# A change to a kernel

A Trainium2 kernel in raw Bass. Each change is traced through the code before it is run; then its result is given, and at the end why.

## The inputs

The reference program's inputs, by name, type and shape:

~~~text
L0_attn_x: float32 [16, 256, 128]
L0_attn_w_qkv: float32 [128, 384]
L0_attn_b_qkv: float32 [384]
L0_attn_w_out: float32 [128, 128]
L0_attn_b_out: float32 [128]
L0_attn_w1_rpe: float32 [1, 32]
L0_attn_b1_rpe: float32 [32]
L0_attn_w2_rpe: float32 [32, 16]
L0_attn_b2_rpe: float32 [16]
L0_ffn_router_weight: float32 [8, 128]
L0_ffn_router_bias: float32 [8]
L0_ffn_gate_up_proj: float32 [8, 128, 512]
L0_ffn_gate_up_bias: float32 [8, 512]
L0_ffn_down_proj: float32 [8, 256, 128]
L0_ffn_down_bias: float32 [8, 128]
L1_attn_qk_w: float32 [128, 256]
L1_attn_qk_b: float32 [256]
L1_attn_v_w: float32 [128, 128]
L1_attn_cproj_w: float32 [128, 128]
L1_attn_resid_gain: float32 [1, 16, 1, 1]
L1_attn_skip_gain: float32 [1, 16, 1, 1]
L1_attn_centre_gain: float32 [1, 16, 1, 1]
L1_ffn_W: float32 [128, 128]
L1_ffn_b: float32 [128]
L1_ffn_V_r: float32 [128, 32]
L1_ffn_C: float32 [128, 32]
~~~

## The kernel

This version passes the check below. Parts that the changes do not touch are left out, as marked.

~~~python
from contextlib import ExitStack
import concourse.bass as bass
from concourse import mybir
ALU = mybir.AluOpType
ACT = mybir.ActivationFunctionType
F32 = mybir.dt.float32
BF16 = mybir.dt.bfloat16
U32 = mybir.dt.uint32
I32 = mybir.dt.int32
AX = mybir.AxisListType
P = 128
B, T, D = 16, 256, 128
H, HD = 16, 8
Q4 = 4
NT = B * T // P
E, I = 8, 256
TOPK = 2
G = 8
# ... lines 19 to 25 left out
EPS = 1e-5
QSCALE = float(HD) ** -0.5
NEG = -1.0e30
PARTS = 3
# ... lines 30 to 33 left out
MROW = 96
REL = 512
TAB = 384
C_EYE, C_MA, C_MB = 0, P, 2 * P
# ... lines 38 to 48 left out
class Step:
# ... lines 50 to 57 left out
    def buf(self, d=0):
        return (self.k + d) % self.period
class Shared:
    pass
def build(nc, x_in, w_qkv, b_qkv, w_out, b_out, w1_rpe, b1_rpe, w2_rpe, b2_rpe, router_w, router_b,
          gu_w, gu_b, down_w, down_b, qk_w, qk_b, v_w, cproj_w, resid, skip, centre, f_w, f_b, f_v, f_c,
          consts, rel, out):
    with ExitStack() as ctx:
        def sb(name, shape, dt=F32):
            return ctx.enter_context(nc.sbuf_tensor(name, shape, dt))
        def sem(name):
            return ctx.enter_context(nc.semaphore(name))
        v = Shared()
        v.sem = sem
# ... lines 72 to 76 left out
        v.ps = ctx.enter_context(nc.psum_tensor("ps", [P, 8, 512], F32))
        v.x = sb("x", [P, NT, D])
        v.rows = sb("rows", [P, NT, D + 2])
        v.gate = v.rows[:, :, 0:D]
        v.xnT = sb("xnT", [P, NT * P])
        v.probs = sb("probs", [P, 8, 1024])
        v.qs = sb("qs", [P, 3, H, T], BF16)
        v.ks = sb("ks", [P, 3, H, T], BF16)
# ... lines 85 to 87 left out
        v.nothing = sb("nothing", [P, 2 * H])
# ... lines 89 to 91 left out
        v.cst = sb("cst", [P, C_ALL])
        v.eyeb = sb("eyeb", [P, P], BF16)
        v.maskA = sb("maskA", [P, P], BF16)
        v.maskB = sb("maskB", [P, P], BF16)
        v.wqk0 = sb("wqk0", [P, 2, P])
# ... lines 97 to 102 left out
        v.bo = sb("bo", [P, D])
        v.onesT = sb("onesT", [P, T])
        v.cols = sb("cols", [P, 8])
        v.rwT = sb("rwT", [P, E])
# ... lines 107 to 118 left out
        v.mx = sb("mx", [P, 3, 2, H])
# ... lines 120 to 127 left out
        v.stat = sb("stat", [P, 4, NT])
# ... lines 129 to 135 left out
        v.mv = v.probs[:, 6, 6 * NT:8 * NT].rearrange("p (k t n) -> p k t n", k=4, n=2)
# ... lines 137 to 145 left out
        first = attention(nc, v, 0, setup(nc, v))
# ... lines 147 to 153 left out
def setup(nc, v):
    sem = v.sem
    ps, cst, x, gate, xnT = v.ps, v.cst, v.x, v.gate, v.xnT
    at = [0]
# ... lines 158 to 193 left out
    router_mm, router_cp = sem("su_router_mm"), sem("su_router_cp")
# ... lines 195 to 197 left out
    ln, rs, shift, norm = sem("su_ln"), sem("su_rs"), sem("su_shift"), sem("su_norm")
# ... lines 199 to 204 left out
    def small_weights(dve):
        dve.wait_ge(small_mm, 1)
        nc.vector.tensor_scalar(v.cols[:, 0:1], ps[:, 2, 0:1], QSCALE, None, ALU.mult).then_inc(small_cp, 1)
        nc.vector.tensor_copy(v.cols[:, 1:3], ps[:, 2, 1:3]).then_inc(small_cp, 1)
        nc.vector.tensor_scalar(v.cols[:, 3:4], ps[:, 2, 3:4], QSCALE, None, ALU.mult).then_inc(small_cp, 1)
# ... lines 210 to 213 left out
        nc.vector.tensor_copy(bvb, v.cols[:, 2:3].broadcast_to([P, P])).then_inc(small_cp, 1)
    def small_results(dve):
        dve.wait_ge(small_mm, 2)
        nc.vector.tensor_copy(v.bo[:], ps[:, 3, 0:P]).then_inc(small_cp, 1)
# ... lines 218 to 220 left out
        nc.vector.tensor_scalar(v.gub[:, 2:4, :], rows_e[:, 2:4], 1.0, None, ALU.add).then_inc(small_cp, 1)
    def routing(dve, meanwhile):
        L, cand, one1, L2, one2, both, ew = (rt[:, k] for k in range(7))
        m1, m2, rk, gap = (small[:, NT * k:NT * k + NT] for k in range(4))
        cnt, tiles, ends = (small[:, 4 * NT + E * k:4 * NT + E * k + E] for k in range(3))
        rank = cst[:, C_RANK:C_RANK + E].unsqueeze(1).broadcast_to([P, NT, E])
        steps = [0]
        def step(ins):
            ins.then_inc(ro, 1)
# ... lines 230 to 239 left out
        dve.wait_ge(lg, G)
# ... lines 241 to 245 left out
        nc.vector.tensor_tensor(both, one1, one2, ALU.add).then_inc(chosen, 1)
        nc.vector.tensor_tensor(ew, L, wide(m1), ALU.subtract).then_inc(chosen, 1)
        nc.vector.tensor_tensor(gap, m2, m1, ALU.subtract).then_inc(chosen, 1)
# ... lines 249 to 265 left out
        for k, hot in enumerate((one1, one2)):
# ... lines 267 to 269 left out
            step(nc.vector.tensor_scalar(v.rowid[:, k, :], cst[:, C_ROWS:C_SPARE], float(k * B * T), None, ALU.add))
        own = one1.rearrange("p t e -> p (t e)")[0:1, 0:SLOT_TILES]
        step(nc.vector.tensor_scalar(own, cst[0:1, C_TILES + NT:C_ROWS], ends[0:1, 0:1], None, ALU.is_ge))
        for e in range(1, E - 1):
            step(nc.vector.scalar_tensor_tensor(own, cst[0:1, C_TILES + NT:C_ROWS], ends[0:1, e:e + 1], own,
                                                ALU.is_ge, ALU.add))
        step(nc.vector.tensor_copy(v.owner[:], own))
        dve.wait_ge(ex, 2)
        step(nc.vector.tensor_reduce(m2, ew, AX.X, ALU.add))
        step(nc.vector.reciprocal(v.wt[:, 0, :], m2))
        step(nc.vector.tensor_tensor(v.wt[:, 1, :], v.wt[:, 0, :], gap, ALU.mult))
        assert steps[0] == ROUTED
    def sync(sp):
# ... lines 283 to 285 left out
        sp.dma_start(cst[:, :], v.consts[:, :]).then_inc(c_load, 16)
# ... lines 287 to 320 left out
        sp.dma_start(v.slots_in[:, :].rearrange("(t p) d -> p t d", p=P),
                     zero.unsqueeze(1).broadcast_to([P, SLOT_TILES, D + 2])).then_inc(slots_zero, 16)
# ... lines 323 to 326 left out
        for i, src in enumerate((v.bias_r, v.bias_f)):
# ... lines 328 to 336 left out
    def gpsimd(pool, rests):
        for buf in range(3):
            nc.gpsimd.memset(v.qs[:, buf].bitcast(F32), 0.0).then_inc(zeroed, 1)
            nc.gpsimd.memset(v.ks[:, buf].bitcast(F32), 0.0).then_inc(zeroed, 1)
        nc.gpsimd.memset(v.vpad[:], 0.0).then_inc(zeroed, 1)
        nc.gpsimd.memset(v.nothing[:], 0.0).then_inc(zeroed, 1)
        pool.wait_ge(zeroed, 8)
        nc.gpsimd.memset(v.vpad[:].rearrange("p b c (i w) -> p (b c i) w", w=32)[:, :, HD:2 * HD], 1.0
                         ).then_inc(zeroed, 1)
        pool.wait_ge(zeroed, 9)
        nc.gpsimd.memset(v.ks[MROW:P].rearrange("p b h t -> p (b h t)").bitcast(F32), PAIR_OF_MINUS_ONES).then_inc(zeroed, 1)
        pool.wait_ge(zeroed, 10)
        rests()
        pool.wait_ge(slots_zero, 16)
        pool.wait_ge(ro, ROUTED)
    def vector(dve):
        nc.vector.memset(v.eps[:], EPS).then_inc(ln, 1)
# ... lines 354 to 359 left out
        layernorm_moments(nc, dve, v, ln, x_load, 0)
        layernorm_shift(nc, dve, v, rs, shift, 0)
        layernorm_moments(nc, dve, v, ln, x_load, 1)
        dve.wait_ge(r_load, 16 * R_LOADS)
        nc.vector.tensor_scalar(hid[0:RPE, :], relb, rpc[:, 0:1], rpc[:, 1:2], ALU.mult, ALU.add).then_inc(hidden, 1)
        layernorm_shift(nc, dve, v, rs, shift, 1)
# ... lines 366 to 369 left out
        layernorm_moments(nc, dve, v, ln, x_load, 2)
        dve.wait_ge(c_load, 16 * 3)
        nc.vector.tensor_copy(v.eyeb[:], eye).then_inc(copied, 1)
        nc.vector.tensor_copy(v.maskA[:], cst[:, C_MA:C_MA + P]).then_inc(copied, 1)
        layernorm_shift(nc, dve, v, rs, shift, 2)
        layernorm_moments(nc, dve, v, ln, x_load, 3)
        nc.vector.tensor_copy(v.maskB[:], cst[:, C_MB:C_MB + P]).then_inc(copied, 1)
        nc.vector.tensor_copy(flipb, flip).then_inc(copied, 1)
        layernorm_shift(nc, dve, v, rs, shift, 3)
# ... lines 379 to 382 left out
        for src, dst in ((wqkv, v.wqk0), (wqk, v.wqk1)):
# ... lines 384 to 391 left out
        nc.vector.tensor_copy(rowsp[:, 5, :].rearrange("p (h d) -> p h d", d=HD),
                              gains[0:1, 1, :].unsqueeze(2).broadcast_to([1, H, HD])).then_inc(copied, 1)
        nc.vector.tensor_scalar(rowsp[:, 6, :].rearrange("p (h d) -> p h d", d=HD),
                                gains[0:1, 2, :].unsqueeze(2).broadcast_to([1, H, HD]), -1.0, None, ALU.mult
                                ).then_inc(copied, 1)
        nc.vector.tensor_copy(v.wv0[:], wqkv[:, 2 * P:3 * P]).then_inc(copied, 1)
        nc.vector.tensor_tensor(v.wvs[:].rearrange("p (h d) -> p h d", d=HD),
                                v.wv1[:].rearrange("p (h d) -> p h d", d=HD),
                                gains[:, 0, :].unsqueeze(2).broadcast_to([P, H, HD]), ALU.mult).then_inc(copied, 1)
        dve.wait_ge(eb_load, 48)
        for c in range(PARTS):
            nc.vector.tensor_copy(b3[:, c, :], blast).then_inc(eb_parts, 1)
            if c < PARTS - 1:
                dve.wait_ge(eb_parts, 2 * c + 2)
                nc.vector.tensor_tensor(blast, blast, b3[:, c, :], ALU.subtract).then_inc(eb_parts, 1)
                dve.wait_ge(eb_parts, 2 * c + 3)
# ... lines 408 to 423 stand in the diff
        parts_one()
        parts_two()
        for k in range(2 * NB):
            act.wait_ge(tab_mm, k + 1)
            n = k % NB
            nc.scalar.activation(tabs[k // NB][:, 512 * n:512 * n + 512], ps[:, 4 + k % 3, :], ACT.Copy).then_inc(tab_cp, 1)
# ... lines 430 to 435 left out
    def tensor(pe, projections):
# ... lines 437 to 442 left out
        def small_columns():
            pe.wait_ge(copied, 5 + 4 + 13)
            for k in range(7):
                nc.tensor.matmul(ps[:, 2, k:k + 1], rowsp[:, k, :], v.ones[0:1, 0:1], start=True, stop=True)
            nc.tensor.matmul(ps[0:RANK, 2, 128:256], fv, eye, start=True, stop=True)
            nc.tensor.matmul(ps[0:RANK, 2, 256:384], fc, eye, start=True, stop=True)
            pe.wait_ge(eb_load, 48)
# ... lines 450 to 456 stand in the diff
                    pe.wait_ge(trc, g - 1)
                pe.wait_ge(norm, 4 * g + 4)
                for c in range(4):
                    mm = nc.tensor.transpose(ps[:, 4 + g % 2, P * c:P * c + P], gate[:, 4 * g + c, :], eye)
# ... lines 461 to 466 stand in the diff
                mm.then_inc(lg, 1)
            if g == 2:
                pe.wait_ge(copied, 5)
                pe.wait_ge(hidden, 6)
                for k in range(2):
                    nc.tensor.matmul(ps[0:H, k, :], w2p, hid[:, REL * k:REL * k + REL], start=True, stop=True).then_inc(bias_mm, 1)
# ... lines 473 to 475 left out
        for k in range(2 * NB):
# ... lines 477 to 486 left out
            if k == 3:
                pe.wait_ge(chosen, 1)
                both = rt[:, 5].rearrange("p t e -> p (t e)")
                nc.tensor.matmul(ps[:, 0, 0:NT * E], cst[:, C_BEFORE:C_BEFORE + P], both, start=True, stop=True)
# ... lines 491 to 494 left out
def layernorm_moments(nc, dve, v, ln, x_load, k):
    dve.wait_ge(x_load[k // 2], 16)
    for c in range(8):
        nc.vector.bn_stats(v.bst[:, k, c, :], v.x[:, 8 * k + c, :]).then_inc(ln, 1)
    dve.wait_ge(ln, 1 + 16 * k + 8)
    for c in range(8):
        nc.vector.bn_aggr(v.mv[:, k, c, :], v.bst[:, k, c, :]).then_inc(ln, 1)
def layernorm_shift(nc, dve, v, rs, shift, k):
    r, m = v.stat[:, 2, 8 * k:8 * k + 8], v.stat[:, 3, 8 * k:8 * k + 8]
    dve.wait_ge(rs, k + 1)
    nc.vector.reciprocal(r, r).then_inc(shift, 1)
    dve.wait_ge(shift, 2 * k + 1)
    nc.vector.scalar_tensor_tensor(m, v.mv[:, k, :, 0], -1.0, r, ALU.mult, ALU.mult).then_inc(shift, 1)
def layernorm_root(nc, act, v, ln, rs, k):
    act.wait_ge(ln, 1 + 16 * (k + 1))
    nc.scalar.activation(v.stat[:, 2, 8 * k:8 * k + 8], v.mv[:, k, :, 1], ACT.Sqrt, bias=v.eps[:, 0:1]).then_inc(rs, 1)
def layernorm_apply(nc, act, v, shift, norm, g):
    act.wait_ge(shift, 2 * (g // 2 + 1))
    for t in range(4 * g, 4 * g + 4):
        nc.scalar.activation(v.gate[:, t, :], v.x[:, t, :], ACT.Identity, bias=v.stat[:, 3, t:t + 1],
                             scale=v.stat[:, 2, t:t + 1]).then_inc(norm, 1)
def pipeline(eng, body, first, loop, rounds, last, period, count, between=None):
    for k in range(first, loop):
# ... lines 518 to 525 left out
def experts(nc, v, before):
    sem = v.sem
    ps, cst, wgu, wdn, biases = v.ps, v.cst, v.wgu, v.wdn, v.biases
    eye = cst[:, C_EYE:C_EYE + P]
    at = [0]
    def take(n):
        at[0] += n
        return v.probs[:].rearrange("p a b -> p (a b)")[:, at[0] - n:at[0]]
# ... lines 534 to 559 left out
    def stored(eng, s, d):
        eng.wait_ge(y_store[s.buf(d) % 4], 16 * (2 * s.turn(d) + s.buf(d) // 4 + 1))
    def sync(sp):
        def body(s):
            if s.has(1):
                b = s.buf(1)
# ... lines 566 to 575 left out
    def tensor(pe):
        held = {}
        def body(s):
            if s.has(1):
                b = s.buf(1)
# ... lines 581 to 584 left out
            if s.has():
                b = s.buf() % 2
# ... lines 587 to 590 left out
                for c in range(4):
                    mm = nc.tensor.matmul(ps[:, b, P * c:P * c + P], stage[:, b, P * c:P * c + P], xgT[:, b, :],
                                          start=True, stop=True)
                mm.then_inc(gu_full, 1)
            if s.has(-2):
                e2 = owner(pe, nc.tensor, held, s, -2)
                b = s.buf(-2) % 2
# ... lines 598 to 610 left out
    def scalar(act):
        held = {}
        def body(s):
            if s.has(1):
                b = s.buf(1) % 2
# ... lines 616 to 619 left out
                nc.scalar.activation(xgT[:, b, :], ps[:, 2 + b, 0:P], ACT.Copy).then_inc(x_evac, 1)
                nc.scalar.activation(stage[:, b, :], wgu[:, bass.ds(e1, 1), :].rearrange("p a n -> p (a n)"), ACT.Copy
                                     ).then_inc(staged, 1)
            if s.has():
                b = s.buf() % 2
# ... lines 625 to 628 left out
            if s.has(-2):
                b = s.buf(-2)
# ... lines 631 to 634 left out
                nc.scalar.activation(yo[:, b % 4, :], ps[:, 4 + b % 2, 0:D], ACT.Copy, scale=share[:, b:b + 1]
# ... lines 636 to 639 left out
    def vector(dve):
        held = {}
        def body(s):
            if s.has():
                b = s.buf() % 2
# ... lines 645 to 649 left out
                for c in range(4):
                    dst = (gt if c < 2 else up)[:, b, P * (c % 2):P * (c % 2) + P]
                    nc.vector.tensor_scalar(dst, ps[:, b, P * c:P * c + P], v.gub[:, c, bass.ds(e, 1)],
                                            LIMIT if c < 2 else LIMIT + 1.0, ALU.add, ALU.min).then_inc(clipped, 1)
            if s.has(-1):
                b = s.buf(-1) % 2
# ... lines 656 to 659 left out
                nc.vector.scalar_tensor_tensor(ac[:, b, :], up[:, b, :], 1.0 - LIMIT, gl[:, b, :], ALU.max, ALU.mult
# ... lines 661 to 663 left out
                b = s.buf(-1)
                nc.vector.tensor_tensor(rows[:, b:b + 1], xg[:, b, D:D + 1], cst[:, C_SPARE + b:C_SPARE + b + 1], ALU.max
# ... lines 666 to 668 left out
    def gpsimd(pool):
        def body(s):
            if s.has(-3):
                pool.wait_ge(y_evac, s.n(-3) + 1)
                pool.wait_ge(row_done, s.n(-3) + 1)
            if s.has(-1):
                b = s.buf(-1)
                pool.wait_ge(x_full, s.n(-1) + 1)
                nc.gpsimd.tensor_tensor(share[:, b:b + 1], xg[:, b, D + 1:D + 2], v.nothing[:, 0:1], ALU.add
                                        ).then_inc(weighed, 1)
            if s.has(-3):
                b = s.buf(-3)
                nc.gpsimd.indirect_dma_start(v.mixed[:, :], bass.IndirectOffsetOnAxis(ap=rows[:, b:b + 1], axis=0),
                                             yo[:, b % 4, :], None).then_inc(y_store[b % 4], 16)
        before[1](pool)
        run(pool, body)
    return sync, gpsimd, vector, scalar, tensor
def middle(nc, v, before):
    sem = v.sem
    ps, gate, x, xnT, cst, stat = v.ps, v.gate, v.x, v.xnT, v.cst, v.stat
    eye = cst[:, C_EYE:C_EYE + P]
    fb = v.biases[:, E * P:BIASES * P]
    flat = v.probs[:].rearrange("p a b -> p (a b)")
    ys = flat[:, 0:4096].rearrange("p (g k n) -> p g k n", g=4, k=TOPK)
    bst = flat[:, 4096:4144].rearrange("p (g t k) -> p g t k", g=2, t=4)
    mv = flat[:, 4144:4176].rearrange("p (g t k) -> p g t k", g=4, t=4)
    got = [sem(f"mi_loaded{i}") for i in range(4)]
    cleared = sem("mi_stacks_cleared")
    mix, s1 = sem("mi_mix"), sem("mi_silu")
# ... lines 698 to 705 stand in the diff
    def four(a):
        return a.rearrange("p (t d) -> p t d", d=D)
    def sync(sp):
        before[0](sp)
        for g in range(G):
            if g >= 4:
                sp.wait_ge(res, RES * (g - 4) + 1)
            for k in range(TOPK):
# ... lines 714 to 720 stand in the diff
        pool.wait_ge(halved, 1)
        def mixture(g):
# ... lines 723 to 759 stand in the diff
            for c in range(4):
# ... lines 761 to 788 stand in the diff
        def ffn_silu(g):
            act.wait_ge(fm, g + 1)
# ... lines 791 to 806 stand in the diff
        def turn(g):
            pe.wait_ge(nrm, 4 * (g + 1))
            if g >= 3:
                pe.wait_ge(trc, g - 2)
            for c in range(4):
                mm = nc.tensor.transpose(ps[:, g % 3, P * c:P * c + P], gate[:, 4 * g + c, :], eye)
            mm.then_inc(tr, 1)
        def product(g):
# ... lines 815 to 817 left out
            nc.tensor.matmul(ps[:, 3 + g % 4, :], v.onesb[:], fb.unsqueeze(1).broadcast_to([P, 4, D]),
                             start=True, stop=False, skip_group_check=True)
            for c in range(4):
                t = 4 * g + c
                o = ps[:, 3 + g % 4, D * c:D * c + D]
                mm = nc.tensor.matmul(o, xnT[:, P * t:P * t + P], v.feff[:], start=False, stop=True,
                                      skip_group_check=True)
            mm.then_inc(fm, 1)
        for g in range(G + 1):
            if g < G:
# ... lines 828 to 834 stand in the diff
    return sync, gpsimd, vector, scalar, tensor
class Units:
    def __init__(self, count, lead):
        self.count = count
        self.order = [("A", j) for j in range(lead)]
        for j in range(count - lead):
            self.order += [("B", j), ("A", j + lead)]
        self.order += [("B", j) for j in range(count - lead, count)]
    def exists(self, k, kind):
        return 0 <= (k if kind == "A" else k - 1) < B
    def slot(self, k, pos):
# ... lines 846 to 855 left out
def attention(nc, v, layer, ahead_of=None):
    U = Units(8, 4) if layer == 0 else Units(6, 3)
    NU = U.count
    ps, x, gate, xnT, probs, qs, ks = v.ps, v.x, v.gate, v.xnT, v.probs, v.qs, v.ks
    vpad, cols, xb, cum, ev, raw, rec = v.vpad, v.cols, v.xb, v.cum, v.ev, v.raw, v.rec
    qkf, qkr, qk3, mx, mres, m3, mT = v.qkf, v.qkr, v.qk3, v.mx, v.mres, v.m3, v.mT
    rden, on, yt, eyeb, maskA, maskB = v.rden, v.on, v.yt, v.eyeb, v.maskA, v.maskB
    wqk, wo = (v.wqk0, v.wo0) if layer == 0 else (v.wqk1, v.wo1)
    bq, bk = (0, 1) if layer == 0 else (3, 4)
# ... lines 865 to 870 stand in the diff
    used = {"A": sem("a_used"), "B": sem("b_used")}
    exp_done = sem("exp_done") if layer == 0 else used["B"]
    pv_done = sem("pv_done")
    if layer == 0:
        taken, biased = sem("b_taken"), sem("b_biased")
    qk_full, v_full = sem("qk_full"), sem("v_full")
# ... lines 877 to 879 left out
    s1_done, r1_done, s2_done, s3_done = sem("s1"), sem("r1"), sem("s2"), sem("s3")
# ... lines 881 to 891 left out
    else:
        e_full, e_evac, shaped = sem("e_full"), sem("e_evac"), sem("shaped")
        masked = sem("masked")
        fin_done = sem("fin")
        out_st = sem("out_st")
    STACK_DMAS = 2
    first = Step(-2, 0, 3, B)
# ... lines 899 to 909 left out
    MISC = ["QK", "V", "E", "Y", "M"] if layer else ["QK", "V", "Y", "M"]
# ... lines 911 to 915 left out
    def misc_free(eng, s, use):
        at = MISC.index(use)
        for back in range(0, -3, -1):
            for m in reversed(MISC[:at] if back == 0 else MISC):
# ... lines 920 to 922 left out
    def heads_of(kind, j):
        if layer == 0:
            return range(4 * (j // 2), 4 * (j // 2) + 4), j % 2, T
        if j < 4:
            return range(4 * j, 4 * j + 4), (1 if kind == "A" else 0), T
        return range(8 * (j - 4), 8 * (j - 4) + 8), (0 if kind == "A" else 1), P
    def apart(k):
        return ASIDE if k >= HELP else ()
    def freed(s, d, j):
        m, aside = s.n(d), apart(s.k + d)
        if not aside:
            return used["B"], NU * (m - 1) + j + 1
        if j in aside:
            return taken, len(aside) * (m - HELP) + aside.index(j) + 1
        before = sum(i not in aside for i in range(j))
        return used["B"], NU * (HELP - 1) + (NU - len(aside)) * (m - HELP) + before + 1
# ... lines 939 to 944 left out
    def sync(sp):
        def ahead(*counts):
            return [c if isinstance(c, int) else sp.snap(sp.to_reg(c)) for c in counts]
        def stacks(s):
            b = s.buf(1)
            stored, scored = ahead(16 * PART_DMAS * (s.n(1) + 1), NU * (s.n(-2) + 1))
# ... lines 951 to 956 stand in the diff
        def parts(s, c):
            b = s.buf(2)
            (done,) = ahead(s.n(2) + 1)
            sp.wait_ge((s1_done, s2_done, s3_done)[c], done)
            for a in range(2):
                sp.dma_start(v.parts_d[b, a, PART_ROWS[a][c]].rearrange("r p t -> p r t"),
                             qk3[:, a, c, :].unsqueeze(1).broadcast_to([P, PARTS - c, T])
# ... lines 964 to 988 left out
        def inverses_in(s):
            (written,) = ahead(16 * (s.n(INV) + 1))
            sp.wait_ge(rec_st, written)
            sp.dma_start(rden[:], v.rec_d[:, :].unsqueeze(1).broadcast_to([H, HD, T])).then_inc(rec_ld, 16)
        def maxima(s):
            b = s.buf()
            (turned,) = ahead(s.n() + 1)
            sp.wait_ge(mt_evac, turned)
            sp.dma_start(qs[MROW:MROW + PARTS, b].rearrange("c h (u p) -> c (h u) p", p=P), mT[:]
# ... lines 998 to 1027 left out
                    inverses_in(s)
                if s.has(2):
                    parts(s, 2)
                if s.has(-2):
                    sums_in(s)
                if s.has():
                    maxima(s)
# ... lines 1035 to 1042 stand in the diff
            sp.wait_ge(v.b_zero, 1)
            sp.dma_start(v.biases[0:PARTS, :], v.bias3_d[:].rearrange("c r n -> c (r n)")).then_inc(v.b_load, 16)
            sp.wait_ge(pv_done, NU * B)
            def division(k):
                if k == 6:
                    sums_in(last)
                    outputs_in(last)
# ... lines 1050 to 1055 left out
    def rest_one(eng, ops, s):
        eng.wait_ge(s1_done, s.n(2) + 1)
        ops.tensor_tensor(qkr[:], qkf[:], qk3[:, :, 0, :], ALU.subtract).then_inc(r1_done, 1)
    def rest_two(eng, ops, s):
        eng.wait_ge(s2_done, s.n(2) + 1)
        ops.tensor_tensor(qk3[:, :, 2, :], qkr[:], qk3[:, :, 1, :], ALU.subtract).then_inc(s3_done, 1)
    def parts_gpsimd(pool, s):
        m = mx[:, s.buf()].rearrange("p t h -> p h t")
        nothing = v.nothing[:].rearrange("p (h t) -> p h t", t=2)
        n = 4 * s.n()
        pool.wait_ge(used["A"], NU * (s.n() + 1))
        pool.wait_ge(mt_full, s.n(-1) + 1)
        nc.gpsimd.tensor_tensor(m3[:, 0], m, nothing, ALU.add).then_inc(max_parts, 1)
        pool.wait_ge(max_parts, n + 1)
        nc.gpsimd.tensor_tensor(mres[:], m, m3[:, 0], ALU.subtract).then_inc(max_parts, 1)
        pool.wait_ge(max_parts, n + 2)
        nc.gpsimd.tensor_tensor(m3[:, 1], mres[:], nothing, ALU.add).then_inc(max_parts, 1)
        pool.wait_ge(max_parts, n + 3)
        nc.gpsimd.tensor_tensor(m3[:, 2], mres[:], m3[:, 1], ALU.subtract).then_inc(max_parts, 1)
    def bias_aside(pool, s, n, j):
        heads, c, _ = heads_of("B", j)
# ... lines 1077 to 1079 left out
        nc.gpsimd.tensor_tensor(p, p, v.tabB[:, heads[0]:heads[0] + 4, off:off + T], ALU.add).then_inc(biased, 1)
    def gpsimd(pool):
        def rests():
            rest_one(pool, nc.gpsimd, first)
            rest_two(pool, nc.gpsimd, first)
        if layer == 0:
            ahead_of[1](pool, rests)
            for k in range(TOPK):
                if k:
                    pool.wait_ge(sorted_in, 16 * NT)
                nc.gpsimd.tensor_copy(v.rows[:, :, D:D + 1], v.rowid[:, k].unsqueeze(2)).then_inc(labelled, 1)
                nc.gpsimd.tensor_copy(v.rows[:, :, D + 1:D + 2], v.wt[:, k].unsqueeze(2)).then_inc(labelled, 1)
# ... lines 1092 to 1101 left out
        def scale(s):
# ... lines 1103 to 1106 left out
            nc.gpsimd.tensor_tensor(on[:], raw[:], rden[:], ALU.mult).then_inc(on_done, 1)
        def running_mean(s):
            pool.wait_ge(e_evac, 2 * (s.n(DIV) + 1))
            nc.gpsimd.tensor_tensor(cum[:], cum[:], v.share, ALU.mult).then_inc(shaped, 1)
            pool.wait_ge(shaped, 2 * s.n(DIV) + 1)
            nc.gpsimd.tensor_tensor(on[:], on[:], cum[:], ALU.add).then_inc(shaped, 1)
        def residual(s):
            y = yt[:].rearrange("p (c d) -> p c d", c=2)
            pool.wait_ge(y_evac, s.n(DIV) + 1)
            nc.gpsimd.tensor_tensor(y, x[:, bass.ds(s.n(DIV) * 2, 2), :], y, ALU.add).then_inc(fin_done, 1)
        def second_body(s):
            if s.has(DIV):
                scale(s)
            if s.has():
                tokens(s)
            if s.has(2):
                rest_one(pool, nc.gpsimd, s)
                rest_two(pool, nc.gpsimd, s)
            if s.has(DIV):
                running_mean(s)
            if s.has():
                parts_gpsimd(pool, s)
            if s.has(DIV):
                residual(s)
        def body(s):
            if s.has() and s.k >= HELP:
                tokens(s)
            if s.has(2) and (layer or s.k >= HELP):
                rest_one(pool, nc.gpsimd, s)
            for n, j in enumerate(apart(s.k)):
                if n == 1 and s.has(2):
                    rest_two(pool, nc.gpsimd, s)
                if n == 2 and s.has():
                    parts_gpsimd(pool, s)
                if s.has(-1):
                    bias_aside(pool, s, n, j)
# ... lines 1143 to 1156 stand in the diff
        def add_bias(s, j, slot):
            heads, c, _ = heads_of("B", j)
            off = P * (1 - c)
            dve.wait_ge(full["B"], NU * s.n(-1) + j + 1)
            if s.has(-2):
                dve.wait_ge(pv_done, NU * s.n(-2) + j + 1)
            nc.vector.tensor_tensor(probs[:, j, :].rearrange("p (h n) -> p h n", n=T),
                                    ring[:, slot].rearrange("p (h n) -> p h n", n=T),
                                    v.tabB[:, heads[0]:heads[0] + 4, off:off + T], ALU.add).then_inc(used["B"], 1)
# ... lines 1166 to 1168 left out
        def scale(s):
# ... lines 1170 to 1173 left out
            nc.vector.tensor_tensor(on[:], raw[:], rden[:], ALU.mult).then_inc(on_done, 1)
        def add_shape(s):
# ... lines 1176 to 1178 left out
            nc.vector.tensor_tensor_scan(cum[:], v.onesT[:], misc[:, 0:T], 0.0, ALU.mult, ALU.add).then_inc(e_evac, 1)
            dve.wait_ge(on_done, s.n(DIV) + 1)
            nc.vector.scalar_tensor_tensor(on[:], misc[:, 0:T], cols[:, 5:6], on[:], ALU.mult, ALU.add
                                           ).then_inc(e_evac, 1)
        def causal(s, j, slot):
            dve.wait_ge(full["B"], NU * s.n(-1) + j + 1)
            diagonal = ring[:, slot].rearrange("p (h n) -> p h n", n=T)[:, :, 0:P]
            nc.vector.tensor_tensor(diagonal, diagonal, maskB[:].unsqueeze(1).broadcast_to([P, 4, P]), ALU.add
                                    ).then_inc(masked, 1)
        def maximum_parts(s):
            m = mx[:, s.buf()].rearrange("p t h -> p h t")
            n = 4 * s.n()
            dve.wait_ge(used["A"], NU * (s.n() + 1))
# ... lines 1192 to 1195 left out
            nc.vector.tensor_tensor(mres[:], m, m3[:, 0], ALU.subtract).then_inc(max_parts, 1)
# ... lines 1197 to 1199 left out
            nc.vector.tensor_tensor(m3[:, 2], mres[:], m3[:, 1], ALU.subtract).then_inc(max_parts, 1)
        def project(s):
# ... lines 1202 to 1204 left out
            g = gate[:, bass.ds(s.n(DIV) * 2, 2), :]
            if layer == 0:
                if s.k == 3:
                    dve.wait_ge(sorted_in, 16 * TOPK * NT)
                nc.vector.tensor_tensor(g, o, v.bo[:].unsqueeze(1).broadcast_to([P, 2, D]), ALU.add).then_inc(y_evac, 1)
            else:
                if s.has(DIV - 1):
                    dve.wait_ge(out_st, 16 * (s.n(DIV - 1) + 1))
                nc.vector.tensor_tensor(y, o, g, ALU.mult).then_inc(y_evac, 1)
        def body(s):
            for pos, (kind, j) in enumerate(U.order):
                if pos == SCALE and s.has(DIV):
                    scale(s)
                if layer and pos == 8 and s.has(DIV):
                    add_shape(s)
                if U.exists(s.k, kind):
                    if kind == "A":
                        maximum(s, j, U.slot(s.k, pos))
                    elif layer == 0 and j not in apart(s.k):
                        add_bias(s, j, U.slot(s.k, pos))
                    elif layer and j < 4:
                        causal(s, j, U.slot(s.k, pos))
                if kind == "A" and j == NU - 1 and s.has() and (layer == 0 and s.k < HELP):
# ... lines 1228 to 1230 left out
                if layer == 0 and s.has(2):
                    if pos == 4 and s.k < HELP:
                        rest_one(dve, nc.vector, s)
                    if pos == 7 and s.k < HELP:
                        rest_two(dve, nc.vector, s)
                if pos == PROJECT and s.has(DIV):
                    project(s)
            if layer == 0 and s.k == B:
                dve.wait_ge(full["A"], NU * B)
                nc.vector.memset(v.biases.bitcast(F32), 0.0).then_inc(v.b_zero, 1)
        ahead_of[2](dve)
        emit(dve, body)
        if layer == 0:
            def division(k):
                if k == 0:
                    scale(last)
# ... lines 1247 to 1250 left out
                if k == 6:
                    scale(drained)
                    project(drained)
            late.vector = division
    def scalar(act):
        def parts_one(s):
# ... lines 1257 to 1259 left out
            nc.scalar.activation(qkf[:, 0], misc[:, 0:T], ACT.Identity, bias=cols[:, bq:bq + 1], scale=QSCALE
                                 ).then_inc(qk_evac, 1)
            nc.scalar.activation(qkf[:, 1], misc[:, T:2 * T], ACT.Identity, bias=cols[:, bk:bk + 1]
# ... lines 1263 to 1266 left out
            nc.scalar.activation(qk3[:, :, 0, :], qkf[:], ACT.Copy).then_inc(s1_done, 1)
        def parts_two(s):
            act.wait_ge(r1_done, s.n(2) + 1)
            nc.scalar.activation(qk3[:, :, 1, :], qkr[:], ACT.Copy).then_inc(s2_done, 1)
        def values(s):
            b = s.buf()
# ... lines 1273 to 1277 left out
            for c in range(2):
                nc.scalar.activation(dst[:, 4 * c:4 * c + 4, :, 0:HD],
                                           pv[:, c, :].rearrange("p (q i d) -> p q i d", q=4, i=4), ACT.Copy
                                     ).then_inc(v_evac, 1)
        def max_rows(s):
# ... lines 1283 to 1285 left out
            nc.scalar.activation(mT[:], misc[0:PARTS * 2 * H, 0:P // 2].bitcast(BF16), ACT.Copy).then_inc(mt_evac, 1)
        def exponential(s, j, slot):
# ... lines 1288 to 1293 left out
            else:
# ... lines 1295 to 1300 left out
                nc.scalar.activation(probs[:, j, :], ring[:, slot], ACT.Exp).then_inc(exp_done, 1)
        def take(s, j, slot):
# ... lines 1303 to 1305 left out
            nc.scalar.activation(probs[:, j, :], ring[:, slot], ACT.Copy).then_inc(taken, 1)
        def outputs(s):
# ... lines 1308 to 1310 left out
            nc.scalar.activation(ev[:].rearrange("p r t -> p (r t)"), od, ACT.Copy).then_inc(ev_done, 1)
# ... lines 1312 to 1315 left out
        def body(s):
            if layer == 0 and s.k < HELP and s.has():
                if s.has(-1):
                    act.wait_ge(v_full, s.n(-1) + 1)
                nc.scalar.activation(xb[:], xnT[:, bass.ds(s.n() * T, T)], ACT.Copy).then_inc(xb_done, 1)
            for pos, (kind, j) in enumerate(U.order):
# ... lines 1322 to 1325 left out
                if kind == "B" and U.exists(s.k, kind):
                    for what, i in (SEQ[j] if apart(s.k) else (("exp", j),)):
                        if what == "take":
                            take(s, i, U.slot(s.k, pos))
                        else:
                            exponential(s, i, U.slot(s.k, pos))
# ... lines 1332 to 1347 left out
        ahead_of[3](act, lambda: parts_one(first), lambda: parts_two(first))
        if layer:
            act.wait_ge(v.transposed, G)
# ... lines 1351 to 1353 left out
    def tensor(pe):
        def batch_tokens(s, d):
            return xnT[:, bass.ds(s.n(d) * T, T)]
        def slot_free(s, pos):
            former = U.before(s.k, pos)
            if former:
                kind, j, back = former
                if kind == "A":
                    pe.wait_ge(used["A"], NU * s.n(back) + j + 1)
                else:
                    pe.wait_ge(*freed(s, back, j))
        def first_pass(s, pos, j):
            b, o = s.buf(), ring[:, U.slot(s.k, pos)]
            heads, t, w = heads_of("A", j)
# ... lines 1368 to 1370 left out
            for n, h in enumerate(heads):
                last = n == len(heads) - 1
                q = qs[0:MROW, b, h, P * t:P * t + P]
                at = o[:, w * n:w * n + w]
                if layer == 0:
                    if n % 2 == 0:
                        off = P * (1 - t)
# ... lines 1378 to 1394 stand in the diff
            b, o = s.buf(-1), ring[:, U.slot(s.k, pos)]
            heads, c, w = heads_of("B", j)
            if j == 0:
                pe.wait_ge(max_ld, 16 * (s.n(-1) + 1))
            slot_free(s, pos)
            for n, h in enumerate(heads):
                k = ks[0:MROW + PARTS, b, h, P * c:P * c + P]
                at = o[:, w * n:w * n + w]
                if w == T:
                    mm = nc.tensor.matmul(at, k, qs[0:MROW + PARTS, b, h, :], start=(n % 2 == 0), stop=True, skip_group_check=True)
                else:
                    if n % 4 == 0:
                        nc.tensor.matmul(o[:, P * n:P * n + 4 * P], eyeb[:], maskB[:].unsqueeze(1).broadcast_to([P, 4, P]),
                                         start=True, stop=False, skip_group_check=True)
                    mm = nc.tensor.matmul(at, k, qs[0:MROW + PARTS, b, h, P:T], start=False, stop=True, skip_group_check=True)
                if n == len(heads) - 1:
                    mm.then_inc(full["B"], 1)
        def values(s, d, j):
            b = s.buf(d)
            heads, c, w = heads_of("B", j)
# ... lines 1415 to 1420 left out
            for n, h in enumerate(heads):
                i, q = h // 4, h % 4
                at = 32 * i - 16 * (i // 2)
                mm = nc.tensor.matmul(od[32 * q:32 * q + 32, T * (i % 2) + t0:T * (i % 2) + T],
                                      vpad[:, b, 4 * c + q, at:at + 32], probs[:, j, w * n:w * n + w],
                                      start=(j == 0 and i == 0), stop=(j == NU - 1), skip_group_check=True)
            mm.then_inc(pv_done, 1)
        def projections(s):
            misc_free(pe, s, "QK")
            for a in range(2):
                mm = nc.tensor.matmul(misc[:, T * a:T * a + T], wqk[:, a, :], batch_tokens(s, 2), start=True, stop=True)
            mm.then_inc(qk_full, 1)
        def outputs(s):
# ... lines 1434 to 1438 left out
            for c in range(2):
                mm = nc.tensor.matmul(misc[:, D * c:D * c + D], on[:, P * c:P * c + P], wo[:], start=True, stop=True)
            mm.then_inc(y_full, 1)
        def turn_maxima(s):
            misc_free(pe, s, "M")
            pe.wait_ge(max_parts, 4 * (s.n() + 1))
            nc.tensor.transpose(misc[0:PARTS * 2 * H, 0:P // 2].bitcast(BF16),
                                m3[:].rearrange("p c h t -> p (c h t)"), eyeb[:]).then_inc(mt_full, 1)
        def body(s):
            for pos, (kind, j) in enumerate(U.order):
# ... lines 1449 to 1453 left out
                if pos == V and s.has():
# ... lines 1455 to 1457 left out
                    for c in range(2):
                        mm = nc.tensor.matmul(misc[:, P * c:P * c + P], xb[:, P * c:P * c + P], w,
                                              start=True, stop=True)
                    mm.then_inc(v_full, 1)
# ... lines 1462 to 1468 left out
                if U.exists(s.k, kind):
                    (first_pass if kind == "A" else second_pass)(s, pos, j)
# ... lines 1471 to 1475 left out
        ahead_of[4](pe, lambda: projections(first))
# ... lines 1477 to 1492 left out
def _constants():
# ... lines 1494 to 1499 left out
    c[:, C_MA:C_MA + P] = np.where(n <= p, 0.0, NEG)
    c[:, C_MB:C_MB + P] = np.where(n >= p, 0.0, NEG)
# ... lines 1502 to 1527 left out
    shape = inputs["L0_attn_x"].shape
# ... lines 1529 to 1532 left out
~~~

## The check

Each version is built for the chip and then run in the instruction-level simulator with its race detector on. The run must end, and the outputs must be finite and agree with the reference within bounds. A version can fail by a data race, a semaphore race, a deadlock, NaN or inf, wrong values, a read of memory that it has not written, or a refusal by the build. The simulator fills memory that was never written with NaN and refuses most reads of bytes that still belong to an earlier tile.

## Change 1, to the kernel above

~~~diff
--- before.py
+++ after.py
@@ -408,16 +408,18 @@
         small_weights(dve)
         routing(dve, small_results)
     def scalar(act, parts_one, parts_two):
-        act.wait_ge(router_mm, 1)
-        nc.scalar.activation(v.rwT[:], ps[:, 3, 0:E], ACT.Copy).then_inc(router_cp, 1)
         def transposed(groups):
             for g in groups:
                 act.wait_ge(tr, g + 1)
                 nc.scalar.activation(xnT[:, 512 * g:512 * g + 512], ps[:, 4 + g % 2, :], ACT.Copy).then_inc(trc, 1)
+        layernorm_root(nc, act, v, ln, rs, 0)
         for g in range(G):
-            if g % 2 == 0:
-                layernorm_root(nc, act, v, ln, rs, g // 2)
+            if g % 2 == 1 and g < G - 1:
+                layernorm_root(nc, act, v, ln, rs, g // 2 + 1)
             layernorm_apply(nc, act, v, shift, norm, g)
+            if g == 0:
+                act.wait_ge(router_mm, 1)
+                nc.scalar.activation(v.rwT[:], ps[:, 3, 0:E], ACT.Copy).then_inc(router_cp, 1)
             transposed(range(max(g - 1, 0), g))
         transposed(range(G - 1, G))
         act.wait_ge(small_cp, 7)
@@ -450,7 +452,6 @@
             nc.tensor.transpose(ps[:, 2, 384:384 + 4 * E], braw[0:4 * E, :], eye[0:4 * E, 0:4 * E]).then_inc(small_mm, 1)
         pe.wait_ge(c_load, 16 * 3)
         nc.tensor.transpose(ps[:, 3, 0:E], rw, eye[0:E, 0:E]).then_inc(router_mm, 1)
-        pe.wait_ge(router_cp, 1)
         for g in range(G + 1):
             if g < G:
                 if g >= 2:
@@ -461,6 +462,8 @@
                 mm.then_inc(tr, 1)
             if g >= 1:
                 pe.wait_ge(trc, g)
+                if g == 1:
+                    pe.wait_ge(router_cp, 1)
                 for t in range(4 * g - 4, 4 * g):
                     mm = nc.tensor.matmul(ps[:, 3, 2 * P + E * t:2 * P + E * t + E], xnT[:, P * t:P * t + P], v.rwT[:],
                                           start=(t == 0), stop=True, skip_group_check=True)
@@ -698,8 +701,8 @@
     scaled = sem("mi_scaled")
     res, nrm = sem("mi_residual"), sem("mi_normalise")
     fin = sem("mi_scale_and_shift")
-    RES = 9
-    halved = sem("mi_exponent")
+    RES = 11
+    halved, rows_ready = sem("mi_exponent"), sem("mi_causal_rows")
     tr, trc, fm, gd = sem("mi_tr"), sem("mi_trc"), sem("mi_ffn"), sem("mi_gate")
     def tiles(a, g):
         return a[:, 4 * g:4 * g + 4, :]
@@ -714,7 +717,7 @@
                 first = SPARE + B * T * k + 4 * P * g
                 sp.dma_start(four(ys[:, g % 4, k]),
                              v.mixed[first:first + 4 * P, :].rearrange("(c p) d -> p c d", p=P)).then_inc(got[g % 4], 16)
-    def gpsimd(pool):
+    def gpsimd(pool, rest_one, rest_two):
         before[1](pool)
         minus_half = flat[:, 4176:4180]
         nc.gpsimd.memset(minus_half, -0.5).then_inc(halved, 1)
@@ -723,37 +726,39 @@
             y, z = ys[:, g % 4, 0], ys[:, g % 4, 1]
             pool.wait_ge(got[g % 4], 32 * (g // 4 + 1))
             nc.gpsimd.tensor_tensor(y, y, z, ALU.add).then_inc(mix, 1)
-        def gated(g):
-            z = four(ys[:, g % 4, 1])
-            pool.wait_ge(s1, g + 1)
-            nc.gpsimd.tensor_tensor(z, four(ys[:, g % 4, 0]), tiles(gate, g), ALU.mult).then_inc(scaled, 1)
         def scale_and_shift(g):
             r, m = stat[:, 2, 4 * g:4 * g + 4], stat[:, 3, 4 * g:4 * g + 4]
             pool.wait_ge(res, RES * (g + 1))
-            nc.gpsimd.tensor_scalar(r, mv[:, g % 4, 0:4, 1], EPS, None, ALU.add).then_inc(fin, 1)
-            pool.wait_ge(fin, 3 * g + 1)
-            nc.gpsimd.tensor_tensor(r, r, minus_half, ALU.pow).then_inc(fin, 1)
-            pool.wait_ge(fin, 3 * g + 2)
+            nc.gpsimd.tensor_tensor(r, mv[:, g % 4, 0:4, 1], minus_half, ALU.pow).then_inc(fin, 1)
+            pool.wait_ge(fin, 2 * g + 1)
             nc.gpsimd.tensor_tensor(m, mv[:, g % 4, 0:4, 0], r, ALU.mult).then_inc(fin, 1)
-        for g in range(G + 2):
+        for g in range(G + 1):
             if g < G:
                 mixture(g)
-            if 1 <= g <= G:
-                gated(g - 1)
-            if g >= 2:
-                scale_and_shift(g - 2)
-            if g in (5, 6):
-                nc.gpsimd.memset(v.qs[:, g - 4].bitcast(F32), 0.0).then_inc(cleared, 1)
+            if g >= 1:
+                scale_and_shift(g - 1)
+            if g in (3, 4):
+                nc.gpsimd.memset(v.qs[:, g - 2].bitcast(F32), 0.0).then_inc(cleared, 1)
+            if g == 5:
+                nc.gpsimd.memset(v.ks[:, 1].bitcast(F32), 0.0).then_inc(cleared, 1)
+            if g == 6:
+                rest_one()
             if g == 7:
-                nc.gpsimd.memset(v.ks[:, 1].bitcast(F32), 0.0).then_inc(cleared, 1)
+                rest_two()
         nc.gpsimd.tensor_scalar(v.share, v.share, v.cols[:, 6:7], None, ALU.mult).then_inc(cleared, 1)
         pool.wait_ge(cleared, 4)
         nc.gpsimd.memset(v.ks[MROW:P, 1].bitcast(F32), PAIR_OF_MINUS_ONES).then_inc(cleared, 1)
     def vector(dve):
         before[2](dve)
+        nc.vector.memset(v.wqk0[:, 0, :], 0.0).then_inc(rows_ready, 1)
+        nc.vector.tensor_copy(v.wqk0[:, 1, :], cst[:, C_MA:C_MA + P]).then_inc(rows_ready, 1)
+        dve.wait_ge(rows_ready, 2)
         def residual(g):
+            z = four(ys[:, g % 4, 0])
+            dve.wait_ge(s1, g + 1)
+            nc.vector.tensor_tensor(z, z, tiles(gate, g), ALU.mult).then_inc(scaled, 1)
             dve.wait_ge(scaled, g + 1)
-            nc.vector.tensor_tensor(tiles(x, g), tiles(x, g), four(ys[:, g % 4, 1]), ALU.add).then_inc(res, 1)
+            nc.vector.tensor_tensor(tiles(x, g), tiles(x, g), z, ALU.add).then_inc(res, 1)
         def moments(g):
             n = RES * g + 1
             dve.wait_ge(res, n)
@@ -761,28 +766,28 @@
                 nc.vector.bn_stats(bst[:, g % 2, c, :], x[:, 4 * g + c, :]).then_inc(res, 1)
             dve.wait_ge(res, n + 4)
             if g >= 4:
-                dve.wait_ge(fin, 3 * (g - 3))
+                dve.wait_ge(fin, 2 * (g - 3))
             for c in range(4):
                 nc.vector.bn_aggr(mv[:, g % 4, c, :], bst[:, g % 2, c, :]).then_inc(res, 1)
-        def normalise(g):
-            z = tiles(gate, g)
-            dve.wait_ge(fin, 3 * g + 3)
-            for c in range(4):
-                t = 4 * g + c
-                nc.vector.tensor_scalar(gate[:, t, :], x[:, t, :], stat[:, 2, t:t + 1], stat[:, 3, t:t + 1],
-                                        ALU.mult, ALU.subtract).then_inc(nrm, 1)
-        for g in range(G + 1):
-            if g < G:
-                residual(g)
-                moments(g)
-            if g >= 1:
-                normalise(g - 1)
+            mean, var = mv[:, g % 4, 0:4, 0], mv[:, g % 4, 0:4, 1]
+            dve.wait_ge(res, n + 8)
+            nc.vector.tensor_scalar(var, var, EPS, None, ALU.add).then_inc(res, 1)
+            nc.vector.tensor_scalar(mean, mean, -1.0, None, ALU.mult).then_inc(res, 1)
+        for g in range(G):
+            residual(g)
+            moments(g)
     def scalar(act, parts_one, parts_two):
         before[3](act)
         def mixture_silu(g):
             y = ys[:, g % 4, 0]
             act.wait_ge(mix, g + 1)
             nc.scalar.activation(y, y, ACT.Silu).then_inc(s1, 1)
+        def normalise(g):
+            act.wait_ge(fin, 2 * (g + 1))
+            for c in range(4):
+                t = 4 * g + c
+                nc.scalar.activation(gate[:, t, :], x[:, t, :], ACT.Identity, bias=stat[:, 3, t:t + 1],
+                                     scale=stat[:, 2, t:t + 1]).then_inc(nrm, 1)
         def transposed(g):
             act.wait_ge(tr, g + 1)
             nc.scalar.activation(xnT[:, 512 * g:512 * g + 512], ps[:, g % 3, :], ACT.Copy).then_inc(trc, 1)
@@ -791,16 +796,18 @@
             nc.scalar.activation(tiles(gate, g), four(ps[:, 3 + g % 4, :]), ACT.Silu).then_inc(gd, 1)
         for g in range(2):
             mixture_silu(g)
-        for g in range(G + 1):
+        for g in range(G + 2):
+            if g < G:
+                normalise(g)
             if g + 2 < G:
                 mixture_silu(g + 2)
-            if g < G:
-                transposed(g)
-            if g >= 1:
-                ffn_silu(g - 1)
+            if 1 <= g <= G:
+                transposed(g - 1)
+            if g >= 2:
+                ffn_silu(g - 2)
             if g == 4:
                 parts_one()
-            if g == 5:
+            if g == 6:
                 parts_two()
     def tensor(pe, projections):
         before[4](pe)
@@ -828,7 +835,7 @@
                 turn(g)
             if g >= 1:
                 product(g - 1)
-            if g == 3:
+            if g == 2:
                 projections()
         pe.wait_ge(gd, G)
     v.transposed, v.cleared = trc, cleared
@@ -865,6 +872,7 @@
     ring = ps[:, 0:6, :].rearrange("p (s b) n -> p s (b n)", s=3)
     od = ps[:, 6, :]
     misc = ps[:, 7, :]
+    causal_rows = v.wqk0[:].rearrange("p a n -> p (a n)")
     def sem(name):
         return v.sem(f"l{layer}_{name}")
     full = {"A": sem("a_full"), "B": sem("b_full")}
@@ -951,6 +959,8 @@
             sp.wait_ge(part_st, stored)
             if s.has(-2):
                 sp.wait_ge(full["B"], scored)
+            if layer and s.k == 0:
+                sp.wait_ge(v.cleared, 5)
             for a, stack in ((0, qs), (1, ks)):
                 sp.dma_start(stack[0:QROWS, b].rearrange("r h t -> r (h t)"),
                              v.parts_d[b, a].rearrange("r (d h) t -> (r d) (h t)", d=HD)).then_inc(stack_ld[b], 16)
@@ -1035,8 +1045,6 @@
         ahead_of[0](sp)
         for c in range(PARTS):
             parts(first, c)
-        if layer:
-            sp.wait_ge(v.cleared, 5)
         emit(sp, body)
         if layer == 0:
             outputs_out(last)
@@ -1143,14 +1151,21 @@
             if s.has(2) and (layer or s.k >= HELP) and not apart(s.k):
                 rest_two(pool, nc.gpsimd, s)
         if layer:
-            ahead_of[1](pool)
+            ahead_of[1](pool, lambda: rest_one(pool, nc.gpsimd, first), lambda: rest_two(pool, nc.gpsimd, first))
             pool.wait_ge(v.cleared, 5)
-            second_body(first)
         emit(pool, second_body if layer else body)
     def vector(dve):
         def maximum(s, j, slot):
             heads, t, w = heads_of("A", j)
             dve.wait_ge(full["A"], NU * s.n() + j + 1)
+            if layer:
+                nc.vector.tensor_copy(v.bo[:, j:j + 1], v.nothing[:, 0:1])
+                for n, h in enumerate(heads):
+                    scores = ring[:, slot, w * n:w * n + w]
+                    ins = nc.vector.tensor_tensor_reduce(scores, scores, causal_rows[:, T - w:T], 1.0, -3.0e38, ALU.add, ALU.max,
+                                                         mx[:, s.buf(), t, h:h + 1])
+                ins.then_inc(used["A"], 1)
+                return
             nc.vector.tensor_reduce(mx[:, s.buf(), t, heads[0]:heads[-1] + 1],
                                     ring[:, slot].rearrange("p (h n) -> p h n", n=w), AX.X, ALU.max
                                     ).then_inc(used["A"], 1)
@@ -1378,17 +1393,9 @@
                         nc.tensor.matmul(o[:, T * n:T * n + 2 * T], eyeb[:], v.tabA[:, h:h + 2, off:off + T],
                                          start=True, stop=False, skip_group_check=True)
                     mm = nc.tensor.matmul(at, q, ks[0:MROW, b, h, :], start=False, stop=True, skip_group_check=True)
-                elif w == T:
-                    if n % 2 == 0:
-                        diagonal = o[:, T * n:T * n + 2 * T].rearrange("p (h t) -> p h t", t=T)[:, :, P:T]
-                        nc.tensor.matmul(diagonal, eyeb[:], maskA[:].unsqueeze(1).broadcast_to([P, 2, P]),
-                                         start=True, stop=False, skip_group_check=True)
-                    mm = nc.tensor.matmul(at, q, ks[0:MROW, b, h, :], start=False, stop=True, skip_group_check=True)
                 else:
-                    if n % 4 == 0:
-                        nc.tensor.matmul(o[:, P * n:P * n + 4 * P], eyeb[:], maskA[:].unsqueeze(1).broadcast_to([P, 4, P]),
-                                         start=True, stop=False, skip_group_check=True)
-                    mm = nc.tensor.matmul(at, q, ks[0:MROW, b, h, 0:P], start=False, stop=True, skip_group_check=True)
+                    mm = nc.tensor.matmul(at, q, ks[0:MROW, b, h, 0:w], start=(n % (2 * T // w) == 0), stop=True,
+                                          skip_group_check=True)
                 if last:
                     mm.then_inc(full["A"], 1)
         def second_pass(s, pos, j):
~~~

### Trace

1. Hunks in order.
- Setup scalar: `layernorm_root` runs one group earlier; the `rwT` copy out of bank 3 moves behind `layernorm_apply(0)` (`router_mm`, `router_cp`, `ln`, `rs`, `shift`).
- Setup tensor (two hunks): `pe.wait_ge(router_cp, 1)` moves to g == 1.
- Middle: `RES` 9 to 11, new `rows_ready`.
- Middle gpsimd: `gated` and the EPS add removed, `fin` counts 2 per group, memsets at g = 3, 4, 5, `rest_one`/`rest_two` at g = 6, 7.
- Middle vector: `wqk0` rewritten as causal rows; gating in `residual`; `var`, `mean` adjusted; `normalise` leaves.
- Middle scalar: `normalise` arrives, loop reordered, `parts_two` at g == 6.
- Middle tensor: `projections()` at g == 2.
- Attention: `causal_rows` alias; the `cleared` wait moves into `stacks`; `second_body(first)` removed.
- Attention vector, layer 1: a copy into `v.bo[:, j:j + 1]`, then `tensor_tensor_reduce` in place in PSUM.
- Attention tensor, layer 1: mask matmuls removed, new `start`.

2. Setup, Act. Order: root(0), apply(0), rwT copy, root(1), apply(1), transposed(0), and so on; root(2) at g = 3, root(3) at g = 5, none at g = 7. root(1) waits `ln` ≥ 33, given by `layernorm_moments(1)`, which DVE issues after shift(0), needing only `rs` ≥ 1. root(3) waits 65; moments(3) follows shift(2), which needs root(2), already issued. No cycle. Does Act's read of bank 3 meet a PE write? The bank 3 writes at g ≥ 1 come after `pe.wait_ge(router_cp, 1)`; g = 0 writes bank 4 only. The moved wait also covers the read of `rwT`.

3. Middle counts. Per group `res` gets 1 + 4 + 4 + 2 = 11, matching `RES`. For g = 0: waits 1, 5, 9; `scale_and_shift(0)` waits 11. For g = 7: n = 78, waits 78, 82, 86, Pool waits 88 = 8 × 11. `fin`: group g ends at 2g + 2; `moments(4)` waits 2, the end of `scale_and_shift(0)`, which frees `mv` slot 0. SP waits `res` ≥ 11(g − 4) + 1, the residual add, the last reader of `ys` slot g % 4 part 0; part 1 was read by `mixture`, upstream through `mix`, `s1`, `scaled`. Arithmetic: r = (var + EPS)^−0.5, m = −mean · r, Act computes x · r + m, equal to the former x · r − mean · r. `cleared` still totals 3 + 1 + 1 = 5.

4. Middle, cycles. Act at g = 4: normalise(4), silu(6), transposed(3), ffn_silu(2), parts_one, which needs `qk_full`; PE issues projections after turn(2), product(1), needing `nrm` ≥ 12 and `trc` ≥ 2, given at Act's g = 2. Pool at g = 6 runs `scale_and_shift(5)` then `rest_one` (`s1_done`, Act g = 4). Act at g = 6 needs `fin` ≥ 14 from Pool's g = 7, which follows `rest_one` and precedes `rest_two`; parts_two then finds `r1_done`. `scale_and_shift(7)` follows `rest_two` and feeds normalise(7), after parts_two. `turn(g)` waits `trc` ≥ g − 2, given at Act's iteration g − 2. The chain resolves. `normalise(g)` overwrites `gate` tiles after `fin`, which is downstream of the gating read in `residual`. The projections read `xnT` columns 0 to 255, ordered by product(0)'s waits, which are left out.

5. Removed `second_body(first)`. With `first` at k = −2, only `s.has(2)` held, giving `rest_one` and `rest_two`; both now run in the middle loop, with their waits. SP: `stacks` writes buffer `s.buf(1)`; at k = 0 that is buffer 1, now behind `cleared` ≥ 5. At k = −1 it writes buffer 0, which the middle memsets (`qs` 1, 2; `ks` 1) do not touch. `qs` buffer 2 is loaded at k = 1, after SP has passed the wait. Each cleared buffer is covered.

6. `causal_rows`. `wqk0` is [P, 2, P], flat 256 columns: zeros, then `C_MA`. For w = T (t = 1) the slice is 0:256, mask on keys 128 to 255, as the removed `diagonal` did; for w = P the slice 128:256 is the mask alone. Both writes are waited by `dve.wait_ge(rows_ready, 2)` on the reading engine. Layer 0's PE reads of `wqk0` precede `full["A"]` ≥ NU · B, which DVE waits for at k == B; matmuls complete in program order according to the Trainium skill, "PSUM — Partial Sum Buffer". The reduce takes one PSUM tensor input and writes fp32, which is legal.

7. Matmul flags. For w = 256, `start` holds at n = 0, 2; for w = 128, at n = 0, 4: the first write of each 512-column bank. Later heads find cleared bits and overwrite what DVE left. `used["A"]` still gains 1 per unit.

8. `used["A"]` is on the last reduce only. Are the earlier reduces' writes to `mx` and to the ring ordered before Pool's read and PE's rewrite? The DVE queue is FIFO and each reduce writes disjoint columns; the increment fires on the last one's completion. Whether the detector counts earlier instructions as covered, the Trainium skill does not say. This remains possible, not certain.

9. The added copy `nc.vector.tensor_copy(v.bo[:, j:j + 1], v.nothing[:, 0:1])` has no `then_inc`. Earlier accesses: layer 0's `project` reads all of `v.bo` with `y_evac`, and many DVE self-waits follow in the middle phase, so that read is long complete. Then batch 0 writes columns 0 to 5, batch 1 writes columns 0 to 5 again, up to batch 15. Is the second write of column 0 ordered after the first? Unit order for `Units(6, 3)`: A0, A1, A2, B0, A3, B1, A4, B2, A5, B3, B4, B5, with slot = position mod 3 likely, the line being left out. Before the copy, DVE waits `full["A"]` ≥ 6 · n + j + 1. That PE unit went through `slot_free`, which waits on the former user of the slot. Batch 1's A0 matmuls come after batch 0's A3, whose slot wait in batch 0 (no B units exist at k = 0) reaches `used["A"]` of an earlier A unit; later units A4, A5 wait similarly. So `full["A"]` ≥ 7 implies the reduce after the first copy completed. For column 5: batch n's A5 follows, on PE, waits on `used["A"]` from batch n itself, later than batch n − 1's copy. The repeat writes are ordered through `used["A"]` and `full["A"]`, provided completion of a later DVE instruction covers the earlier copy, the same condition as step 8. `v.nothing` was written in setup, and `bo` is not read in layer 1.

10. The copy sits between the previous DVE instruction and the reduce, touching neither operand. `causal` writes a different slot under `full["B"]`. The reduce's seed −3.0e38 is finite; masked scores near −1e30 stay finite, and every row keeps its diagonal entry, so the maxima match the old ones.

11. `nc.gpsimd.tensor_tensor(r, mv[...], minus_half, ALU.pow)` reads a stride-2 SBUF view of 4 elements against 4; SBUF only. `stat` rows 2, 3 for group g were last read in setup. Act's `normalise` reads `x` tiles after `fin`, downstream of the residual add.

12. Weighing. Counts agree, no wait cycle was found, flags and masks reproduce the old scores. No certain fault follows from the printed lines. Possible faults, ranked: a race report on the in-place reduces or the unsignalled `bo` copy; a refusal of `tensor_tensor_reduce` writing PSUM and an accumulator; a cycle through left-out waits of parts_one or projections. The riskiest new access is PE's rewrite of a ring slot after the reduces, closed by `ins.then_inc(used["A"], 1)` with `slot_free`. The forecast is a pass.

Verdict before the run: it passes the check (chance of passing: 66 in 100).

### Result

The version passed the check.

## Why change 1 passed

A near version failed with a data race:

~~~text
RaceCondition: Single-core race (core 0)
WRITE(bo) without proper synchronization with prior op WRITE(bo) which is DVE instruction #976, but this WRITE is only synchronized with DVE instructions through #975.
Prior Instruction I-4245 : DVE TensorCopy wait:S[l1_a_full]>=1 out=[dt.float32@bo_set:[[128, 128], [1, 1]]] in=[dt.float32@nothing_set:[[32, 128], [1, 1]]] 
[cut]
~~~

From that version to this one (the hunks that bear on the fault; 4 others are left out):

~~~diff
--- before.py
+++ after.py
@@ -1156,8 +1160,9 @@
             dve.wait_ge(full["A"], NU * s.n() + j + 1)
             if layer:
-                nc.vector.tensor_copy(v.bo[:, 0:1], v.nothing[:, 0:1])
+                nc.vector.tensor_copy(v.bo[:, j:j + 1], v.nothing[:, 0:1])
                 for n, h in enumerate(heads):
-                    ins = nc.vector.tensor_tensor_reduce(v.bo[:].bitcast(BF16)[:, 0:w], ring[:, slot, w * n:w * n + w], v.wqk0[:].rearrange("p a n -> p (a n)")[:, T - w:T],
-                                                         1.0, NEG, ALU.add, ALU.max, mx[:, s.buf(), t, h:h + 1])
+                    scores = ring[:, slot, w * n:w * n + w]
+                    ins = nc.vector.tensor_tensor_reduce(scores, scores, causal_rows[:, T - w:T], 1.0, -3.0e38, ALU.add, ALU.max,
+                                                         mx[:, s.buf(), t, h:h + 1])
                 ins.then_inc(used["A"], 1)
                 return
~~~

The most exposed place is layer 1's `maximum`. There `nc.vector.tensor_copy(v.bo[:, j:j + 1], v.nothing[:, 0:1])` has no `then_inc` and is followed directly by the reduces.

The rule comes from the message: two VectorE writes of the same bytes race even on one engine, unless a semaphore chain or an explicit drain covers the earlier instruction. The Trainium skill, "VectorE: DVE Perf Modes", measures the hazard for a read after a write and is silent on a write after a write. Harm on a chip from this pair is not run.

In the near version the copy wrote `v.bo[:, 0:1]`, and the next instruction wrote `v.bo[:].bitcast(BF16)[:, 0:w]`, which covers those 4 bytes. The message names the copy (`wait:S[l1_a_full]>=1`, I-4245, #976). It says the later write is synchronized only through #975. That write is cut from the message; it is likely the first reduce.

This version passes `scores, scores` to the reduce, so each head writes its own ring columns and, in layer 1, only the copy writes `bo`. The index `j:j + 1` gives each of the 6 units its own column, rewritten once per batch. The rewrite waits on `full["A"]`. TensorE raises that count after `slot_free` has waited on `used["A"]`, which `ins.then_inc(used["A"], 1)` raises on a reduce issued after the earlier copy. The call of `slot_free` in `first_pass` and the unit it waits for stand in left-out lines.

The trace in hindsight. Steps 9 and 10 decided it: the copy touches neither operand of the reduce, and repeat writes of a `bo` column are chained through `used["A"]` and `full["A"]`.

The pass and the wording "synchronized with DVE instructions through #975" settle the doubt of steps 8 and 9 for the detector: a later VectorE compute instruction's increment covers earlier ones. The pass also settles that the build accepts the reduce and that no wait cycle forms.

Step 4 rested on the left-out waits of `product` and `parts_one`. Step 5 rested on where `stacks` is called, step 6 on where the projections are placed. Steps 9 and 10 guessed the slot rule, and step 11 assumed the last reader of `stat`.

To carry over. When a change adds an unsignalled VectorE write to a scratch tile, list every later write to the same bytes, bitcast views and later loop trips included. Check that each sits behind an explicit drain, or behind a wait whose chain reaches an increment on the earlier write or on a later VectorE compute instruction.
